# Second-layer feed-forward pipeline: new placement of the hidden-row mean and squared-deviation steps on VectorE and ScalarE

A Trainium2 kernel in raw Bass, reviewed for correctness before it was run.

## The reference

~~~python
import numpy as np
import jax
import jax.numpy as jnp
def _softmax(x, axis=-1):
    return jax.nn.softmax(x, axis=axis)
def _gelu(x):
    return jax.nn.gelu(x, approximate=True)
def _silu(x):
    return jax.nn.silu(x)
def _sigmoid(x):
    return jax.nn.sigmoid(x)
def _layernorm(x, axis=-1, eps=1e-05):
    m = jnp.mean(x, axis=axis, keepdims=True)
    v = jnp.var(x, axis=axis, keepdims=True)
    return (x - m) / jnp.sqrt(v + eps)
def _scatter_add(tgt, idx, src, axis=0):
    return tgt.at[idx].add(src)
def _segment_sum(src, seg, n):
    return jax.ops.segment_sum(src, seg, n)
kernel_name = 'mk_recurrent_d2_jaxref_r8_d0f701'
def setup_inputs(seed: int=0):
    np.random.seed(seed)
    _w = jnp.asarray
    def _L0_attn_setup():
        import jax, jax.numpy as jnp
        import numpy as np
        B, S, DIN = (2, 256, 256)
        HQ, HKV, DH = (16, 1, 128)
        key = jax.random.key(seed)
        ks = jax.random.split(key, 9)
        sc_in = 1.0 / np.sqrt(DIN)
        sc_o = 1.0 / np.sqrt(HQ * DH)
        return {'q': jax.random.normal(ks[0], (B, S, DIN), dtype=jnp.float32), 'Wq': jax.random.normal(ks[1], (DIN, HQ * DH), dtype=jnp.float32) * sc_in, 'bq': jnp.zeros((HQ * DH,), dtype=jnp.float32), 'Wk': jax.random.normal(ks[2], (DIN, HKV * DH), dtype=jnp.float32) * sc_in, 'bk': jnp.zeros((HKV * DH,), dtype=jnp.float32), 'Wv': jax.random.normal(ks[3], (DIN, HKV * DH), dtype=jnp.float32) * sc_in, 'bv': jnp.zeros((HKV * DH,), dtype=jnp.float32), 'Wo': jax.random.normal(ks[4], (HQ * DH, DIN), dtype=jnp.float32) * sc_o, 'bo': jnp.zeros((DIN,), dtype=jnp.float32)}
    _L0_attn_in = _L0_attn_setup()
    def _L0_ffn_setup():
        import jax, jax.numpy as jnp
        import numpy as np
        from jax import lax
        E = 64
        H = 256
        I = 88
        G = 8
        TOPK_GROUP = 4
        K = 8
        B, S = (2, 256)
        N = B * S
        CAP = 2 * N * K // E
        SCALE = 2.5
        def _route(x, router_weight, e_bias):
            logits = x.astype(jnp.float32) @ router_weight.astype(jnp.float32).T
            scores = jax.nn.sigmoid(logits)
            sc = scores + e_bias
            n = x.shape[0]
            group_scores = lax.top_k(sc.reshape(n, G, E // G), 2)[0].sum(-1)
            grp_idx = lax.top_k(group_scores, TOPK_GROUP)[1]
            group_mask = jnp.zeros((n, G), jnp.float32).at[jnp.arange(n)[:, None], grp_idx].set(1.0)
            score_mask = jnp.repeat(group_mask, E // G, axis=1)
            masked = jnp.where(score_mask > 0, sc, 0.0)
            topk_idx = lax.top_k(masked, K)[1]
            topk_w = jnp.take_along_axis(scores, topk_idx, axis=1)
            topk_w = topk_w / (topk_w.sum(-1, keepdims=True) + 1e-20)
            return (topk_idx, topk_w * SCALE)
        def _moe_experts(x, topk_idx, topk_w, w_gate, w_up, w_down):
            n = x.shape[0]
            flat_e = topk_idx.reshape(-1)
            rows = jnp.repeat(jnp.arange(n), K)
            oh = jax.nn.one_hot(flat_e, E, dtype=jnp.int32)
            pos = jnp.cumsum(oh, axis=0) - oh
            pos = jnp.take_along_axis(pos, flat_e[:, None], axis=1)[:, 0]
            valid = (pos < CAP).astype(x.dtype)
            p = jnp.minimum(pos, CAP - 1)
            buf = jnp.zeros((E, CAP, H), x.dtype).at[flat_e, p].add(x[rows] * valid[:, None])
            g = jnp.einsum('ech,ehi->eci', buf, w_gate)
            u = jnp.einsum('ech,ehi->eci', buf, w_up)
            y = jnp.einsum('eci,eih->ech', jax.nn.silu(g) * u, w_down)
            y_tok = y[flat_e, p] * (topk_w.reshape(-1) * valid)[:, None]
            return jnp.zeros((n, H), x.dtype).at[rows].add(y_tok)
        def _shared_mlp(x, sh_gate, sh_up, sh_down):
            return jax.nn.silu(x @ sh_gate) * (x @ sh_up) @ sh_down
        key = jax.random.key(seed)
        ks = jax.random.split(key, 9)
        f32 = jnp.float32
        return {'hidden_states': jax.random.normal(ks[0], (B, S, H), f32), 'router_weight': jax.random.normal(ks[1], (E, H), f32) * (2.0 / H) ** 0.5, 'e_bias': jnp.zeros((E,), f32), 'w_gate': jax.random.normal(ks[2], (E, H, I), f32) * (1.0 / H) ** 0.5, 'w_up': jax.random.normal(ks[3], (E, H, I), f32) * (1.0 / H) ** 0.5, 'w_down': jax.random.normal(ks[4], (E, I, H), f32) * (1.0 / I) ** 0.5, 'sh_gate': jax.random.normal(ks[5], (H, I), f32) * (1.0 / H) ** 0.5, 'sh_up': jax.random.normal(ks[6], (H, I), f32) * (1.0 / H) ** 0.5, 'sh_down': jax.random.normal(ks[7], (I, H), f32) * (1.0 / I) ** 0.5}
    _L0_ffn_in = _L0_ffn_setup()
    def _L1_attn_setup():
        import jax, jax.numpy as jnp
        import numpy as np
        HIDDEN = 256
        NUM_HEADS = 16
        NUM_KV_HEADS = 4
        HEAD_DIM = HIDDEN // NUM_HEADS
        Q_PER_KV = NUM_HEADS // NUM_KV_HEADS
        GROUP_SIZE = (Q_PER_KV + 2) * HEAD_DIM
        TOTAL_PROJ = NUM_KV_HEADS * GROUP_SIZE
        SEQ, BATCH = (256, 2)
        key = jax.random.key(seed)
        k1, k2, k3 = jax.random.split(key, 3)
        x = jax.random.normal(k1, (SEQ, BATCH, HIDDEN), dtype=jnp.float32)
        weight_qkv = jax.random.normal(k2, (TOTAL_PROJ, HIDDEN), dtype=jnp.float32) * 0.02
        weight_proj = jax.random.normal(k3, (HIDDEN, NUM_HEADS * HEAD_DIM), dtype=jnp.float32) * 0.02
        return {'x': x, 'weight_qkv': weight_qkv, 'weight_proj': weight_proj}
    _L1_attn_in = _L1_attn_setup()
    def _L1_ffn_setup():
        import jax, jax.numpy as jnp
        import numpy as np
        EPS = 1e-06
        Q_B = 128.0
        def layer_norm(x):
            mean = jnp.mean(x, axis=-1, keepdims=True)
            var = jnp.var(x, axis=-1, keepdims=True)
            return (x - mean) / jnp.sqrt(var + EPS)
        def absmax_quant(x):
            gamma = jnp.max(jnp.abs(x), axis=-1, keepdims=True)
            x_hat = jnp.clip(x * Q_B / gamma, -Q_B + EPS, Q_B - EPS)
            return x_hat * gamma / Q_B
        def ternarize_weights(w):
            gamma = jnp.mean(jnp.abs(w))
            return jnp.sign(jnp.round(w / (gamma + EPS))) * gamma
        def bitlinear(x, w):
            xn = layer_norm(x)
            x_hat = xn + jax.lax.stop_gradient(absmax_quant(xn) - xn)
            w_hat = w + jax.lax.stop_gradient(ternarize_weights(w) - w)
            return jnp.einsum('bsd,od->bso', x_hat, w_hat)
        key = jax.random.key(seed)
        k1, k2, k3 = jax.random.split(key, 3)
        B, S, D = (4, 256, 256)
        x = jax.random.normal(k1, (B, S, D), dtype=jnp.float32)
        w_fc = jax.random.normal(k2, (4 * D, D), dtype=jnp.float32) / np.sqrt(D)
        w_proj = jax.random.normal(k3, (D, 4 * D), dtype=jnp.float32) / np.sqrt(4 * D)
        return {'x': x, 'w_fc': w_fc, 'w_proj': w_proj}
    _L1_ffn_in = _L1_ffn_setup()
    _d = {'L0_attn_q': _L0_attn_in['q'], 'L0_attn_Wq': _L0_attn_in['Wq'], 'L0_attn_bq': _L0_attn_in['bq'], 'L0_attn_Wk': _L0_attn_in['Wk'], 'L0_attn_bk': _L0_attn_in['bk'], 'L0_attn_Wv': _L0_attn_in['Wv'], 'L0_attn_bv': _L0_attn_in['bv'], 'L0_attn_Wo': _L0_attn_in['Wo'], 'L0_attn_bo': _L0_attn_in['bo'], 'L0_ffn_router_weight': _L0_ffn_in['router_weight'], 'L0_ffn_e_bias': _L0_ffn_in['e_bias'], 'L0_ffn_w_gate': _L0_ffn_in['w_gate'], 'L0_ffn_w_up': _L0_ffn_in['w_up'], 'L0_ffn_w_down': _L0_ffn_in['w_down'], 'L0_ffn_sh_gate': _L0_ffn_in['sh_gate'], 'L0_ffn_sh_up': _L0_ffn_in['sh_up'], 'L0_ffn_sh_down': _L0_ffn_in['sh_down'], 'L1_attn_weight_qkv': _L1_attn_in['weight_qkv'], 'L1_attn_weight_proj': _L1_attn_in['weight_proj'], 'L1_ffn_w_fc': _L1_ffn_in['w_fc'], 'L1_ffn_w_proj': _L1_ffn_in['w_proj']}
    _x0 = _d['L0_attn_q']
    _d['L0_attn_q'] = jax.random.normal(jax.random.fold_in(jax.random.key(seed), 1), (2, 1024, 256), dtype=_x0.dtype)
    del _x0
    return _d
def reference(L0_attn_q, L0_attn_Wq, L0_attn_bq, L0_attn_Wk, L0_attn_bk, L0_attn_Wv, L0_attn_bv, L0_attn_Wo, L0_attn_bo, L0_ffn_router_weight, L0_ffn_e_bias, L0_ffn_w_gate, L0_ffn_w_up, L0_ffn_w_down, L0_ffn_sh_gate, L0_ffn_sh_up, L0_ffn_sh_down, L1_attn_weight_qkv, L1_attn_weight_proj, L1_ffn_w_fc, L1_ffn_w_proj):
    def _L0_attn_ref(q, Wq, bq, Wk, bk, Wv, bv, Wo, bo):
        import jax, jax.numpy as jnp
        import numpy as np
        B, S, DIN = (2, 256, 256)
        HQ, HKV, DH = (16, 1, 128)
        r = HQ // HKV
        lead = q.shape[:-1]
        k_lin = (q @ Wk + bk).reshape(*lead, HKV, DH)
        v_lin = (q @ Wv + bv).reshape(*lead, HKV, DH)
        qx = jnp.swapaxes(v_lin, -3, -2)
        kx = jnp.repeat(jnp.swapaxes(k_lin, -3, -2), r, axis=-3)
        vx = jnp.repeat(qx, r, axis=-3)
        scores = jnp.einsum('...jd,...id->...ji', qx, kx) / DH
        attn = jax.nn.softmax(scores, axis=-1)
        out = jnp.einsum('...jk,...kd->...jd', attn, vx)
        out = jnp.swapaxes(out, -3, -2).reshape(*lead, HQ * DH)
        return out @ Wo + bo
    def _L0_ffn_ref(hidden_states, router_weight, e_bias, w_gate, w_up, w_down, sh_gate, sh_up, sh_down):
        import jax, jax.numpy as jnp
        import numpy as np
        from jax import lax
        E = 64
        H = 256
        I = 88
        G = 8
        TOPK_GROUP = 4
        K = 8
        B, S = (2, 256)
        N = B * S
        CAP = 2 * N * K // E
        SCALE = 2.5
        def _route(x, router_weight, e_bias):
            logits = x.astype(jnp.float32) @ router_weight.astype(jnp.float32).T
            scores = jax.nn.sigmoid(logits)
            sc = scores + e_bias
            n = x.shape[0]
            group_scores = lax.top_k(sc.reshape(n, G, E // G), 2)[0].sum(-1)
            grp_idx = lax.top_k(group_scores, TOPK_GROUP)[1]
            group_mask = jnp.zeros((n, G), jnp.float32).at[jnp.arange(n)[:, None], grp_idx].set(1.0)
            score_mask = jnp.repeat(group_mask, E // G, axis=1)
            masked = jnp.where(score_mask > 0, sc, 0.0)
            topk_idx = lax.top_k(masked, K)[1]
            topk_w = jnp.take_along_axis(scores, topk_idx, axis=1)
            topk_w = topk_w / (topk_w.sum(-1, keepdims=True) + 1e-20)
            return (topk_idx, topk_w * SCALE)
        def _moe_experts(x, topk_idx, topk_w, w_gate, w_up, w_down):
            n = x.shape[0]
            flat_e = topk_idx.reshape(-1)
            rows = jnp.repeat(jnp.arange(n), K)
            oh = jax.nn.one_hot(flat_e, E, dtype=jnp.int32)
            pos = jnp.cumsum(oh, axis=0) - oh
            pos = jnp.take_along_axis(pos, flat_e[:, None], axis=1)[:, 0]
            valid = (pos < CAP).astype(x.dtype)
            p = jnp.minimum(pos, CAP - 1)
            buf = jnp.zeros((E, CAP, H), x.dtype).at[flat_e, p].add(x[rows] * valid[:, None])
            g = jnp.einsum('ech,ehi->eci', buf, w_gate)
            u = jnp.einsum('ech,ehi->eci', buf, w_up)
            y = jnp.einsum('eci,eih->ech', jax.nn.silu(g) * u, w_down)
            y_tok = y[flat_e, p] * (topk_w.reshape(-1) * valid)[:, None]
            return jnp.zeros((n, H), x.dtype).at[rows].add(y_tok)
        def _shared_mlp(x, sh_gate, sh_up, sh_down):
            return jax.nn.silu(x @ sh_gate) * (x @ sh_up) @ sh_down
        orig_shape = hidden_states.shape
        x = hidden_states.reshape(-1, H)
        topk_idx, topk_w = _route(x, router_weight, e_bias)
        moe_out = _moe_experts(x, topk_idx, topk_w.astype(x.dtype), w_gate, w_up, w_down)
        out = moe_out + _shared_mlp(x, sh_gate, sh_up, sh_down)
        return out.reshape(orig_shape)
    def _L1_attn_ref(x, weight_qkv, weight_proj):
        import jax, jax.numpy as jnp
        import numpy as np
        HIDDEN = 256
        NUM_HEADS = 16
        NUM_KV_HEADS = 4
        HEAD_DIM = HIDDEN // NUM_HEADS
        Q_PER_KV = NUM_HEADS // NUM_KV_HEADS
        GROUP_SIZE = (Q_PER_KV + 2) * HEAD_DIM
        TOTAL_PROJ = NUM_KV_HEADS * GROUP_SIZE
        SEQ, BATCH = (256, 2)
        seq, batch, hidden = x.shape
        q_size = Q_PER_KV * HEAD_DIM
        qkv = x.reshape(-1, hidden) @ weight_qkv.T
        qkv = qkv.reshape(-1, NUM_KV_HEADS, GROUP_SIZE)
        q = qkv[:, :, :q_size].reshape(seq, batch, NUM_HEADS, HEAD_DIM)
        k = qkv[:, :, q_size:q_size + HEAD_DIM].reshape(seq, batch, NUM_KV_HEADS, HEAD_DIM)
        v = qkv[:, :, q_size + HEAD_DIM:].reshape(seq, batch, NUM_KV_HEADS, HEAD_DIM)
        k = jnp.repeat(k, Q_PER_KV, axis=2)
        v = jnp.repeat(v, Q_PER_KV, axis=2)
        q = q.transpose(1, 2, 0, 3)
        k = k.transpose(1, 2, 0, 3)
        v = v.transpose(1, 2, 0, 3)
        scale = 1.0 / np.sqrt(HEAD_DIM)
        scores = jnp.einsum('bhqd,bhkd->bhqk', q, k) * scale
        causal = jnp.tril(jnp.ones((seq, seq), dtype=bool))
        scores = jnp.where(causal, scores, jnp.float32(-jnp.inf))
        probs = jax.nn.softmax(scores, axis=-1)
        attn = jnp.einsum('bhqk,bhkd->bhqd', probs, v)
        attn = attn.transpose(2, 0, 1, 3).reshape(seq * batch, NUM_HEADS * HEAD_DIM)
        out = attn @ weight_proj.T
        return out.reshape(seq, batch, hidden)
    def _L1_ffn_ref(x, w_fc, w_proj):
        import jax, jax.numpy as jnp
        import numpy as np
        EPS = 1e-06
        Q_B = 128.0
        def layer_norm(x):
            mean = jnp.mean(x, axis=-1, keepdims=True)
            var = jnp.var(x, axis=-1, keepdims=True)
            return (x - mean) / jnp.sqrt(var + EPS)
        def absmax_quant(x):
            gamma = jnp.max(jnp.abs(x), axis=-1, keepdims=True)
            x_hat = jnp.clip(x * Q_B / gamma, -Q_B + EPS, Q_B - EPS)
            return x_hat * gamma / Q_B
        def ternarize_weights(w):
            gamma = jnp.mean(jnp.abs(w))
            return jnp.sign(jnp.round(w / (gamma + EPS))) * gamma
        def bitlinear(x, w):
            xn = layer_norm(x)
            x_hat = xn + jax.lax.stop_gradient(absmax_quant(xn) - xn)
            w_hat = w + jax.lax.stop_gradient(ternarize_weights(w) - w)
            return jnp.einsum('bsd,od->bso', x_hat, w_hat)
        h = bitlinear(x, w_fc)
        h = jax.nn.gelu(h, approximate=False)
        return bitlinear(h, w_proj)
    x = L0_attn_q
    xn = _layernorm(x, axis=-1)
    s = _L0_attn_ref(xn, L0_attn_Wq, L0_attn_bq, L0_attn_Wk, L0_attn_bk, L0_attn_Wv, L0_attn_bv, L0_attn_Wo, L0_attn_bo)
    g = _silu(_L0_ffn_ref(xn, L0_ffn_router_weight, L0_ffn_e_bias, L0_ffn_w_gate, L0_ffn_w_up, L0_ffn_w_down, L0_ffn_sh_gate, L0_ffn_sh_up, L0_ffn_sh_down))
    x = x + s * g
    xn = _layernorm(x, axis=-1)
    s = _L1_attn_ref(xn, L1_attn_weight_qkv, L1_attn_weight_proj)
    g = _silu(_L1_ffn_ref(xn, L1_ffn_w_fc, L1_ffn_w_proj))
    x = x + s * g
    return x
_drawn_inputs = setup_inputs
def setup_inputs(seed=0):
    import zlib
    import numpy as np
    out = dict(_drawn_inputs(seed))
    spreads = {'L0_attn_bq': (0.0, 0.1),
     'L0_attn_bk': (0.0, 0.8),
     'L0_attn_bv': (0.0, 0.1),
     'L0_attn_bo': (0.0, 0.1),
     'L0_ffn_e_bias': (0.0, 0.292)}
    factors = {'L0_attn_Wk': 8.0, 'L0_attn_Wv': 4.295}
    for name, (base, spread) in spreads.items():
        noise = np.random.default_rng([zlib.crc32(name.encode()), seed]).standard_normal(out[name].shape)
        drawn = base * np.exp(spread * noise) if base else spread * noise
        out[name] = jnp.asarray(drawn.astype(out[name].dtype))
    for name, factor in factors.items():
        out[name] = (out[name] * factor).astype(out[name].dtype)
    return out
~~~

## The kernel before

This version passed the check below.

Parts that the change does not touch are left out, as marked.

~~~python
from contextlib import ExitStack
import concourse.bass as bass
from concourse import mybir
F32 = mybir.dt.float32
F16 = mybir.dt.float16
I32 = mybir.dt.int32
ACT = mybir.ActivationFunctionType
ALU = mybir.AluOpType
AX = mybir.AxisListType
P = 128
BATCH, SEQ, D = 2, 1024, 256
NTOK = BATCH * SEQ
NT = NTOK // P
KH = D // P
HQ, DH = 16, 128
NE, FF, TOPK, GROUPS, TOPG = 64, 88, 8, 8, 4
PER_G = NE // GROUPS
CAP = 128
ROUTE_SCALE = 2.5
NH1, NKV1, HD1 = 16, 4, 16
REP1 = NH1 // NKV1
GS1 = (REP1 + 2) * HD1
QKV1 = NKV1 * GS1
FF1 = 4 * D
QB = 128.0
EPS_LN, EPS_Q = 1e-5, 1e-6
SA, SB = 8, 16
GE = 16
NGE = NE // GE
BIG, SENTINEL = 3.0e38, -3.0e38
SKIP = 1.0e6
XR = 7
WG = 2
WR = 3
YS = 4
EARLY = 2
LATE = 4
STEPS = 4
BESIDE = (NT - EARLY - LATE) * STEPS
POOL_T0 = 10
SUM_AT, TERN_AT = 16, (22, 30, 38, 46)
SC = 4
NP = NT // 2
GT = 2
PREP = 11
ORDER = [p + NP * i for p in range(NP) for i in range(2)]
# ... lines 47 to 49 left out
GATE_AT = (4, 6, 8)
MOMENTS_AT = 15
LATE_STEPS = [(i, step) for i in range(NT - LATE, NT) for step in range(STEPS)]
NEWTON, ROW_STEPS = 11, 8
RSQRT_SEED = 1597463007.0
WSCALE = 256.0
def build(nc, q, Wk, bk, Wv, bv, Wo, bo, rw, eb, wg, wu, wd, sg, su, sd, wqkv, wpo, wfc, wpj, out):
    x_v = q.rearrange("b (t p) d -> p (b t) d", p=P)
    out_v = out.rearrange("b (t p) d -> p (b t) d", p=P)
    tok_d = nc.dram_tensor("tok_d", (NTOK + P, D + NE), F32, kind="Internal").ap()
    acc_d = [nc.dram_tensor(f"acc_d{i}", (NTOK + P, D), F32, kind="Internal").ap() for i in range(2)]
    slot_d = nc.dram_tensor("slot_d", (NE * CAP,), F32, kind="Internal").ap()
    tok_v = tok_d.rearrange("(t p) d -> p t d", p=P)
    acc_v = [a.rearrange("(t p) d -> p t d", p=P) for a in acc_d]
    with ExitStack() as ctx:
        def sb(name, shape, dt=F32):
            return ctx.enter_context(nc.sbuf_tensor(name, shape, dt))
        def sem(name):
            return ctx.enter_context(nc.semaphore(name))
        two = [ctx.enter_context(nc.psum_tensor(f"two{i}", [P, 1024], F32)) for i in range(4)]
# ... lines 70 to 121 left out
        A = sb("A", [P, 8192])
# ... lines 123 to 129 left out
        F = sb("F", [P, 15104])
# ... lines 131 to 142 left out
        H = F[:, 8192:10752].bitcast(F16)
# ... lines 144 to 178 left out
        W = sb("W", [P, 8192])
# ... lines 180 to 425 left out
        def _(sc):
# ... lines 427 to 514 left out
            shared_out(3)
            for t in range(EARLY):
                for step_ in range(STEPS):
                    attention_step(t, step_)
            def prepare(j):
                sc.wait_ge(prep_ps, j + 1)
                b = bk_(2 + j % 2)
                if j < 4:
                    ins = sc.activation(wfcT[:, j // 2, 512 * (j % 2):512 * (j % 2) + 512], b, ACT.Copy)
                elif j < 8:
                    ins = sc.activation(wpjT[:, 2 * (j - 4):2 * (j - 4) + 2, :],
                                        b.rearrange("p (k n) -> p k n", k=2), ACT.Copy)
                elif j == 8:
                    ins = sc.activation(wpoT[:, :, :], b.rearrange("p (k n) -> p k n", k=KH), ACT.Copy)
                else:
                    ins = sc.activation(wqT_hi[:, j - 9, :], b[:, 0:QKV1], ACT.Copy, scale=WSCALE)
                ins.then_inc(prep_ready, 1)
            def turn(n):
                sc.wait_ge(xgT_ps, n + 1)
                if n >= 2:
                    sc.wait_ge(gu_ps, n - 1)
                sc.activation(xgT[n % 2], bk_(2)[:, 0:D].rearrange("p (k n) -> p k n", k=KH), ACT.Copy)\
                    .then_inc(xgT_ready, 1)
            turn(0)
            for n in range(NE):
                if n + 1 < NE:
                    turn(n + 1)
                sc.wait_ge(gu_ps, n + 1)
                if n >= 2:
                    sc.wait_ge(hT_ready, n - 1)
                sc.activation(eth[n % 2], bk_(6 + n % 2)[0:FF, 0:CAP], ACT.Tanh, scale=0.5).then_inc(gtanh_ready, 1)
                if beside(n):
                    attention_step(*beside(n))
                if n == SUM_AT - 2:
                    sc.wait_ge(ld_w1, 32)
                    for m, w in enumerate((wfc_s, wpj_s)):
                        sc.activation(tern_tmp, w.rearrange("p c d -> p (c d)"), ACT.Abs,
                                      accum_out=gsum[:, m:m + 1]).then_inc(gsum_ready, 1)
                        sc.wait_ge(gsum_ready, m + 1)
                if n == SUM_AT:
                    sc.wait_ge(gw_ps, 1)
                    sc.activation(gwv[:, :], bk_(3)[:, 0:2], ACT.Copy, scale=1.0 / (FF1 * D)).then_inc(gw_ready, 1)
            def gate(p):
                sc.wait_ge(acc_ready, p + 1)
                if p >= 2:
                    sc.wait_ge(x1_ready, p - 1)
                sc.activation(tg[p % 2], pair(xn, p), ACT.Tanh, scale=0.5).then_inc(gate_ready, 1)
            def high_q(p):
                sc.wait_ge(qT_ps, p + 1)
                if p:
                    sc.wait_ge(fc_ps, GT * p)
                sc.activation(qT_hi, bk_(0).rearrange("p (q k n) -> p q k n", q=GT, k=KH), ACT.Copy).then_inc(qT_hi_ready, 1)
            def take_qkv(p):
                sc.wait_ge(scale_ready, 2 * p + 2)
                sc.wait_ge(qkv_ps, p + 1)
                if p >= 2:
                    sc.wait_ge(att_ready, p - 1)
                sc.activation(qkv1[p % 2], bk_(1)[:, 0:QKV1].rearrange("p (g c) -> p g c", g=NKV1), ACT.Copy,
                              scale=kvscale[p % 2][:, 1:2]).then_inc(qkv_ready, 1)
                sc.activation(kv0[p % 2], bk_(1)[:, QKV1:512].rearrange("p (g c) -> p g c", g=NKV1), ACT.Copy,
                              scale=kvscale[p % 2][:, 0:1]).then_inc(qkv_ready, 1)
            def gelu(n):
                q_ = n % GT
                sc.wait_ge(scale_ready, 2 * (n // GT) + 2)
                sc.wait_ge(fc_ps, n + 1)
                if n >= 2 * GT:
                    sc.wait_ge(lo_ready, n - 2 * GT + 1)
                sc.activation(hid[n // GT % 2][:, q_, :], two[1][:, :], ACT.Gelu, scale=fcscale[n // GT % 2][:, q_:q_ + 1],
                              accum_out=hsum[:, q_:q_ + 1]).then_inc(gelu_ready, 1)
            def square(n):
                q_ = n % GT
                sc.wait_ge(nmean_ready, n // GT + 1)
                sc.activation(sq[q_], hid[n // GT % 2][:, q_, :], ACT.Square, bias=nmean[:, q_:q_ + 1], scale=1.0,
                              accum_out=ssq[:, q_:q_ + 1]).then_inc(sq_ready, 1)
            def high(n):
                sc.wait_ge(clip_ready, n + 1)
                if n >= GT:
                    sc.wait_ge(hT1_ps, n - GT + 1)
                sc.activation(hi16[n % GT], hid[n // GT % 2][:, n % GT, :], ACT.Copy).then_inc(hi_ready, 1)
            def take_hT(n):
                sc.wait_ge(hT1_ps, n + 1)
                if n >= 2:
                    sc.wait_ge(z_ps, n - 1)
                sc.activation(hiT[n % 2], bk_(4).bitcast(F16), ACT.Copy).then_inc(hT1_ready, 1)
                sc.activation(loT[n % 2], bk_(5).bitcast(F16), ACT.Copy).then_inc(hT1_ready, 1)
            def own_value(p):
                if p:
                    sc.wait_ge(attT_ps, p)
                sc.activation(att_h[0], heads(kv0[p % 2][:, :, HD1:2 * HD1]), ACT.Copy).then_inc(att0_ready, 1)
            def half_tanh(p):
                sc.wait_ge(dif_ready, p + 1)
                sc.activation(td[:, :], dif[:, :], ACT.Tanh, scale=0.5 / HD1 ** 0.5).then_inc(td_ready, 1)
            def take_attT(p):
                sc.wait_ge(attT_ps, p + 1)
                sc.activation(attT, bk_(6).rearrange("p (s k n) -> p s k n", s=2, k=KH), ACT.Copy).then_inc(attT_ready, 1)
            def take_s1(p):
                sc.wait_ge(s1_ps, p + 1)
                if p >= 2:
                    sc.wait_ge(out_ready, GT * (p - 1))
                sc.wait_ge(zhalf_ready, p + 1)
                for q_ in range(GT):
                    ins = sc.activation(s1[p % 2][:, q_, :], bk_(6)[:, D * q_:D * q_ + D], ACT.Copy,
                                        scale=zhalf[p % 2][:, q_:q_ + 1])
                ins.then_inc(s1_ready, 1)
            def gate2(p):
                sc.wait_ge(z_ps, GT * p + GT)
                for q_ in range(GT):
                    sc.activation(tz[:, q_, :], bk_(7)[:, D * q_:D * q_ + D], ACT.Tanh, scale=zhalf[p % 2][:, q_:q_ + 1])\
                        .then_inc(ztanh_ready, 1)
            for k, (t, step_) in enumerate(LATE_STEPS):
                if k < PREP:
                    prepare(k)
                attention_step(t, step_)
                if k in GATE_AT:
                    gate(GATE_AT.index(k))
            high_q(0)
            take_qkv(0)
            for q_ in range(GT):
                gelu(q_)
            high_q(1)
            for p in range(NP + 2):
                if p < NP:
                    for q_ in range(GT):
                        square(GT * p + q_)
                    own_value(p)
                    half_tanh(p)
                if 1 <= p <= NP:
                    take_s1(p - 1)
                if p >= 2:
                    gate2(p - 2)
                if p + 1 < NP:
                    take_qkv(p + 1)
                    for q_ in range(GT):
                        gelu(GT * (p + 1) + q_)
                if p + 2 < NP:
                    high_q(p + 2)
                if p + 3 < NP:
                    gate(p + 3)
                if 1 <= p <= NP:
                    take_hT(GT * (p - 1))
                if p < NP:
                    take_attT(p)
                if 1 <= p <= NP:
                    take_hT(GT * (p - 1) + 1)
                if p < NP:
                    for q_ in range(GT):
                        high(GT * p + q_)
        @block.vector
        def _(ve):
            step = [0]
            def mark(ins):
                step[0] += 1
                ins.then_inc(dve, 1)
                return step[0]
            def then(ins):
                ve.wait_ge(dve, mark(ins))
            def centre(c):
                cols = slice(4 * c, 4 * c + 4)
                ve.wait_ge(ln1_std, c + 1)
                then(ve.reciprocal(rstd[:, cols], rstd[:, cols]))
                for t in range(4 * c, 4 * c + 4):
                    ve.tensor_scalar(xn[:, t, :], x[:, t, :], mv[:, t, 0:1], rstd[:, t:t + 1], ALU.subtract, ALU.mult)\
                        .then_inc(xn_ready, 1)
            for c in range(4):
                ve.wait_ge(ld_x[c], 16)
                for t in range(4 * c, 4 * c + 4):
                    last = mark(ve.bn_stats(st[:, t, :], x[:, t, :]))
                ve.wait_ge(dve, last)
                for t in range(4 * c, 4 * c + 4):
                    last = mark(ve.bn_aggr(mv[:, t, :], st[:, t, :]))
                ve.wait_ge(dve, last)
                ve.tensor_scalar(rstd[:, 4 * c:4 * c + 4], mv[:, 4 * c:4 * c + 4, 1], EPS_LN, None, ALU.add).then_inc(ln1_var, 1)
                if c:
                    centre(c - 1)
            centre(3)
            ve.wait_ge(ld_w0, 6 * 16)
            ve.tensor_scalar(bks[:, :], bkc[:, :], 1.0 / DH, None, ALU.mult).then_inc(bks_ready, 1)
            def shared_product(c):
                ve.wait_ge(stanh_ready, c + 1)
                then(ve.scalar_tensor_tensor(out=sh_a, in0=sh_t, scalar=1.0, in1=bk_(0)[0:FF, :], op0=ALU.add, op1=ALU.mult))
                if c >= 2:
                    ve.wait_ge(sdn_ps, 2 * (c - 1))
                ve.tensor_tensor(sh_h[c % 2], sh_a, bk_(1)[0:FF, :], ALU.mult).then_inc(shT_ready, 1)
            def flat(a):
                return a.rearrange("p t e -> p (t e)")
            ve.wait_ge(tanh_ready, 2)
            then(ve.tensor_scalar(flat(s_sig), flat(s_sig), 0.5, 0.5, ALU.mult, ALU.add))
            then(ve.tensor_tensor(s_sc, s_sig, eb_b[:, :].unsqueeze(1).to_broadcast([P, NT, NE]), ALU.add))
            sc_g = flat(s_sc).rearrange("p (g j) -> p g j", j=PER_G)
            mark(ve.tensor_tensor(t_hi1, sc_g[:, :, 0:4], sc_g[:, :, 4:8], ALU.max))
            then(ve.tensor_tensor(t_lo1, sc_g[:, :, 0:4], sc_g[:, :, 4:8], ALU.min))
            mark(ve.tensor_tensor(t_hi2, t_hi1[:, :, 0:2], t_hi1[:, :, 2:4], ALU.max))
            mark(ve.tensor_tensor(t_m2, t_hi1[:, :, 0:2], t_hi1[:, :, 2:4], ALU.min))
            then(ve.tensor_tensor(t_l2, t_lo1[:, :, 0:2], t_lo1[:, :, 2:4], ALU.max))
            then(ve.tensor_tensor(t_lo2, t_m2, t_l2, ALU.max))
            mark(ve.tensor_tensor(t_hi3, t_hi2[:, :, 0:1], t_hi2[:, :, 1:2], ALU.max))
            mark(ve.tensor_tensor(t_m3, t_hi2[:, :, 0:1], t_hi2[:, :, 1:2], ALU.min))
            then(ve.tensor_tensor(t_l3, t_lo2[:, :, 0:1], t_lo2[:, :, 1:2], ALU.max))
            then(ve.tensor_tensor(t_lo3, t_m3, t_l3, ALU.max))
            ve.wait_ge(consts, 1)
            then(ve.tensor_tensor(gsp[:, :, 0:GROUPS], t_hi3.rearrange("p (t g) j -> p t (g j)", t=NT),
                                  t_lo3.rearrange("p (t g) j -> p t (g j)", t=NT), ALU.add))
            for t in range(NT):
                last = mark(ve.max(mx8[:, t, :], gsp[:, t, 0:GROUPS]))
            ve.wait_ge(dve, last)
            then(ve.tensor_copy(rep8[:, :, 0:TOPG], mx8[:, :, 0:TOPG]))
            for t in range(NT):
                last = mark(ve.match_replace(gr[:, t, :], rep8[:, t, :], gsp[:, t, :], BIG))
            ve.wait_ge(dve, last)
            then(ve.tensor_scalar(gmask[:, :, :], gr[:, :, 0:GROUPS], BIG / 2, None, ALU.is_ge))
            then(ve.tensor_tensor(flat(s_masked).rearrange("p (g j) -> p g j", j=PER_G), sc_g,
                                  gmask[:, :, :].rearrange("p t g -> p (t g)").unsqueeze(2)
                                  .to_broadcast([P, NT * GROUPS, PER_G]), ALU.mult))
            then(ve.tensor_scalar(flat(s_masked), flat(s_masked), 0.0, None, ALU.add))
            for t in range(NT):
                last = mark(ve.max(mx8[:, t, :], s_masked[:, t, :]))
            ve.wait_ge(dve, last)
            for t in range(NT):
                last = mark(ve.match_replace(s_rep[:, t, :], mx8[:, t, :], s_masked[:, t, :], BIG))
            ve.wait_ge(dve, last)
            then(ve.tensor_scalar(sel16, s_rep.rearrange("p t e -> p e t"), BIG / 2, None, ALU.is_ge))
            ve.tensor_tensor_scan(cum16.rearrange("p e t -> p (e t)"), keep16.rearrange("p e t -> p (e t)"),
                                  sel16.rearrange("p e t -> p (e t)"), 0.0, ALU.mult, ALU.add).then_inc(sel_ready, 1)
            ve.wait_ge(kv_ready, 8)
            then(ve.tensor_scalar(flat(s_sel), flat(s_rep), BIG / 2, None, ALU.is_ge))
            shared_product(0)
            ve.wait_ge(pos_ps, 1)
            pos = two[3][:, :].rearrange("p (e t) -> p t e", t=NT)
            mark(ve.tensor_copy(pos_i, pos))
            then(ve.scalar_tensor_tensor(out=s_sel, in0=pos, scalar=float(CAP), in1=s_sel, op0=ALU.is_lt,
                                         op1=ALU.mult))
            mark(ve.tensor_scalar(flat(a_i), flat(pos_i), 4, None, ALU.logical_shift_right))
            then(ve.tensor_scalar(flat(b_i), flat(pos_i), SB - 1, None, ALU.bitwise_and))
            mark(ve.scalar_tensor_tensor(out=a16, in0=s_sel, scalar=-128.0, in1=a_i, op0=ALU.mult, op1=ALU.add))
            then(ve.tensor_copy(b16, b_i))
            def top(t):
                ve.wait_ge(sc_ps, t + 1)
                ve.tensor_reduce(nmax[:, t:t + 1], two[2][:, :], AX.X, ALU.max, negate=True).then_inc(nmax_ready, 1)
            def take_projected(t):
                ve.wait_ge(wo_ps, t + 1)
                ve.scalar_tensor_tensor(out=s0[:, ORDER[t], :], in0=bk_(1)[:, 0:D], scalar=rinv[:, t:t + 1], in1=bo_b[:, :],
                                        op0=ALU.mult, op1=ALU.add).then_inc(s0_ready, 1)
            def attention_step(t, step):
                if step == 0 and t:
                    take_projected(t - 1)
                elif step == 1 and t + 1 < NT:
                    top(t + 1)
                elif step == 2:
                    ve.wait_ge(pT_ps, 2 * t + 2)
                    if t >= 2:
                        ve.wait_ge(o_ps, t - 1)
                    ve.tensor_copy(probT[t % 2][:, 4:8, :], bk_(0).rearrange("p (i j) -> p i j", i=4)).then_inc(pT_dve, 1)
                elif step == 3:
                    ve.wait_ge(probs_ready, t + 1)
                    then(ve.tensor_scalar(rsum[:, t:t + 1], rsum[:, t:t + 1], 2.0, None, ALU.mult))
                    then(ve.reciprocal(rinv[:, t:t + 1], rsum[:, t:t + 1]))
            for a in range(SA):
                ins = ve.tensor_scalar(hot_a[:, :, :, a], a16, float(a - 128), None, ALU.is_equal)
            ins.then_inc(hot_a_ready, 1)
            shared_product(1)
            for b in range(SB):
                ins = ve.tensor_scalar(flat(hot_b[:, b, :, :]), flat(b16), float(b), None, ALU.is_equal)
            ins.then_inc(hot_ready, 1)
            shared_product(2)
            then(ve.scalar_tensor_tensor(out=s_w, in0=s_rep, scalar=BIG / 2, in1=s_sig, op0=ALU.is_ge, op1=ALU.mult))
            then(ve.tensor_reduce(den[:, :], s_w, AX.X, ALU.add))
# ... lines 781 to 848 left out
                    ins = ve.tensor_scalar(y.bitcast(I32), i_, -1.0, RSQRT_SEED, ALU.mult, ALU.add)
                elif k % 3 == 2:
                    ins = ve.tensor_tensor(t_, y, y, ALU.mult)
                elif k % 3 == 0:
                    ins = ve.scalar_tensor_tensor(out=t_, in0=t_, scalar=-0.5, in1=v, op0=ALU.mult, op1=ALU.mult)
                else:
                    ins = ve.scalar_tensor_tensor(out=y, in0=t_, scalar=1.5, in1=y, op0=ALU.add, op1=ALU.mult)
                newton_at[0] = mark(ins)
            def silu(p):
                ve.wait_ge(gate_ready, p + 1)
                ve.scalar_tensor_tensor(out=tg[p % 2], in0=tg[p % 2], scalar=1.0, in1=pair(xn, p), op0=ALU.add, op1=ALU.mult)\
                    .then_inc(silu_ready, 1)
            def moments(p):
                ve.wait_ge(x1_ready, p + 1)
                for q_ in range(GT):
                    last = mark(ve.bn_stats(st1[:, q_, :], x[:, p + NP * q_, :]))
                ve.wait_ge(dve, last)
                for q_ in range(GT):
                    last = mark(ve.bn_aggr(mv1[:, q_, :], st1[:, q_, :]))
                ve.wait_ge(dve, last)
                var = mv1[:, :, 1]
                mark(ve.tensor_scalar(nv[:, 0:GT], var, EPS_LN, None, ALU.add))
                then(ve.tensor_scalar(nv[:, GT:2 * GT], var, 1.0 + EPS_Q, EPS_Q * EPS_LN, ALU.mult, ALU.add))
            row_at = [0]
            def quantise(k, p):
                xp = xq[p % 2]
                if k == 0:
                    if p >= 2:
                        ve.wait_ge(qT_ps, p - 1)
                elif k not in (1, 6):
                    ve.wait_ge(dve, row_at[0])
                if k < 2:
                    ins = ve.tensor_scalar(xp[:, k, :], x[:, p + NP * k, :], mv1[:, k, 0:1], None, ALU.subtract)
                elif k == 2:
                    ins = ve.tensor_reduce(amax[:, :], xp, AX.X, ALU.max, apply_absolute_value=True)
                elif k == 3:
                    ins = ve.reciprocal(qscale[:, :], amax[:, :])
                elif k == 4:
                    ins = ve.tensor_scalar(qscale[:, :], qscale[:, :], QB, None, ALU.mult)
                elif k < 7:
                    q_ = k - 5
                    ins = ve.tensor_scalar(xp[:, q_, :], xp[:, q_, :], qscale[:, q_:q_ + 1], QB, ALU.mult, ALU.min)
                else:
                    ve.tensor_scalar(xp, xp, -QB, None, ALU.max).then_inc(xq_ready, 1)
                    return
                row_at[0] = mark(ins)
            def scales_and_rows(p, cols):
                for k in range(NEWTON):
                    newton(k, cols)
                    if k < ROW_STEPS and p < NP:
                        quantise(k, p)
                    elif ROW_STEPS <= k < ROW_STEPS + GT and 4 <= p:
                        silu2(GT * (p - 4) + k - ROW_STEPS)
                ve.wait_ge(dve, newton_at[0])
            def product_scales(p):
                if p >= 2:
                    ve.wait_ge(qkv_ready, 2 * (p - 1))
                    ve.wait_ge(gelu_ready, GT * (p - 1))
                ve.scalar_tensor_tensor(out=kvscale[p % 2][:, :], in0=amax[:, :], scalar=1.0 / (QB * WSCALE),
                                        in1=ny[:, 0:GT], op0=ALU.mult, op1=ALU.mult).then_inc(scale_ready, 1)
                ve.scalar_tensor_tensor(out=fcscale[p % 2][:, :], in0=amax[:, :], scalar=gwc[:, 0:1], in1=ny[:, GT:2 * GT],
                                        op0=ALU.mult, op1=ALU.mult).then_inc(scale_ready, 1)
            def low_q(p):
                ve.wait_ge(qT_hi_ready, p + 1)
                ve.tensor_tensor(qT_lo, bk_(0).rearrange("p (q k n) -> p q k n", q=GT, k=KH), qT_hi, ALU.subtract)\
                    .then_inc(qT_lo_ready, 1)
            def score_difference(p):
                ve.wait_ge(prod_ready, p + 1)
                ve.tensor_reduce(dif[:, :].rearrange("p (g r) -> p g r", r=REP1), pr, AX.X, ALU.add).then_inc(dif_ready, 1)
            def means(p):
                ve.wait_ge(gelu_ready, GT * p + GT)
                ve.tensor_scalar(nmean[:, :], hsum[:, :], -1.0 / FF1, None, ALU.mult).then_inc(nmean_ready, 1)
            def spreads(p):
                for q_ in range(GT):
                    ve.wait_ge(sq_ready, GT * p + q_ + 1)
                    mark(ve.tensor_reduce(nv[:, 3 * GT + q_:3 * GT + q_ + 1], sq[q_], AX.X, ALU.max))
                then(ve.tensor_scalar(nv[:, 2 * GT:3 * GT], ssq[:, :], 1.0 / FF1, EPS_Q, ALU.mult, ALU.add))
            def hidden_scales(p):
                mark(ve.tensor_scalar(hscale[:, :], ny[:, 3 * GT:], QB, None, ALU.mult))
                got = mark(ve.tensor_tensor(tmpc[:, :], nv[:, 3 * GT:], ny[:, 3 * GT:], ALU.mult))
                ve.wait_ge(dve, got - 1)
                mark(ve.tensor_tensor(hbias[:, :], hscale[:, :], nmean[:, :], ALU.mult))
                ve.wait_ge(dve, got)
                if p >= 2:
                    ve.wait_ge(ztanh_ready, GT * (p - 1))
                    ve.wait_ge(s1_ready, p - 1)
                ve.scalar_tensor_tensor(out=zhalf[p % 2][:, :], in0=tmpc[:, :], scalar=gwc[:, 1:2], in1=ny[:, 2 * GT:3 * GT],
                                        op0=ALU.mult, op1=ALU.mult).then_inc(zhalf_ready, 1)
            def quantise_hidden(p):
                rows = [hid[p % 2][:, q_, :] for q_ in range(GT)]
                ve.wait_ge(dve, step[0])
                for q_, h in enumerate(rows):
                    last = mark(ve.tensor_scalar(h, h, hscale[:, q_:q_ + 1], hbias[:, q_:q_ + 1], ALU.mult, ALU.add))
                ve.wait_ge(dve, last)
                for h in rows:
                    ve.tensor_scalar(h, h, QB, -QB, ALU.min, ALU.max).then_inc(clip_ready, 1)
            def silu2(n):
                p, q_ = n // GT, n % GT
                ve.wait_ge(ztanh_ready, GT * p + GT)
                if p:
                    ve.wait_ge(out_ready, GT * (p - 1) + q_ + 1)
                ve.scalar_tensor_tensor(out=zu[:, q_, :], in0=tz[:, q_, :], scalar=1.0, in1=bk_(7)[:, D * q_:D * q_ + D],
                                        op0=ALU.add, op1=ALU.mult).then_inc(zu_ready, 1)
            for k, (t, step_) in enumerate(LATE_STEPS):
                attention_step(t, step_)
                if k in GATE_AT:
                    silu(GATE_AT.index(k))
                if k == PREP:
                    for j in range(2):
                        low_weights(j)
                if k == MOMENTS_AT:
                    moments(0)
                    scales_and_rows(0, slice(0, 2 * GT))
                    product_scales(0)
            take_projected(NT - 1)
            low_q(0)
            moments(1)
            scales_and_rows(1, slice(0, 2 * GT))
            product_scales(1)
            low_q(1)
            for p in range(NP + 2):
                if p < NP:
                    means(p)
                if p + 2 < NP:
                    moments(p + 2)
                if p < NP:
                    score_difference(p)
                    spreads(p)
                    scales_and_rows(p + 2, slice(0, 4 * GT))
                    hidden_scales(p)
                if p + 2 < NP:
                    product_scales(p + 2)
                    low_q(p + 2)
                if p + 3 < NP:
                    silu(p + 3)
                if p < NP:
                    quantise_hidden(p)
                else:
                    for q_ in range(GT):
                        silu2(GT * (p - 2) + q_)
        @block.tensor
        def _(pe):
            pe.wait_ge(consts, 1)
            pe.wait_ge(ld_w0, 6 * 16)
            for k in range(KH):
                ins = pe.transpose(bk_(4)[:, NE * k:NE * k + NE], rw_s.rearrange("e (n k) -> e k n", k=KH)[:, k, :],
                                   ident[0:NE, 0:NE])
            ins.then_inc(rwT_ps, 1)
            def logits(t):
                pe.wait_ge(xT_ready, t + 1)
                for k in range(KH):
                    ins = pe.matmul(bk_(2 + t // 8)[:, NE * (t % 8):NE * (t % 8) + NE], xT[:, t, k, :], rwT[:, k, :],
                                    start=(k == 0), stop=(k == KH - 1))
                if t % 8 == 7:
                    ins.then_inc(logits_ps, 1)
            for t in range(NT):
                pe.wait_ge(xn_ready, t + 1)
                if t >= 2:
                    pe.wait_ge(xT_ready, t - 1)
                for k in range(KH):
                    ins = pe.transpose(bk_(t % 2)[:, P * k:P * k + P],
                                       xn[:, t, :].rearrange("p (n k) -> p k n", k=KH)[:, k, :], ident[:, :])
                ins.then_inc(xT_ps, 1)
                if t == 0:
                    pe.wait_ge(rwT_ready, 1)
                if t >= 1:
                    logits(t - 1)
            logits(NT - 1)
            def turn_v(c):
                pe.wait_ge(kv_ready, 2 * c + 2)
                if c >= 2:
                    pe.wait_ge(v_ready, c - 1)
                for t in range(4):
                    at = P * (4 * c + t)
                    ins = pe.transpose(bk_(c % 2)[:, P * t:P * t + P], vT[:, at:at + P], ident[:, :])
                ins.then_inc(vt_ps, 1)
            pe.wait_ge(xT_ready, NT)
            for c in range(4):
                if c >= 2:
                    pe.wait_ge(kv_ready, 2 * (c - 1))
                for b, w in ((4, Wk_s), (5, Wv_s)):
                    for k in range(KH):
                        ins = pe.matmul(bk_(b + 2 * (c % 2)), w[:, k, :], xT[:, 4 * c:4 * c + 4, k, :], start=(k == 0),
                                        stop=(k == KH - 1))
                    ins.then_inc(kv_ps, 1)
                if c:
                    turn_v(c - 1)
            turn_v(3)
            pe.wait_ge(ld_sh, 4 * 16)
            def shared_up(c):
                if c:
                    pe.wait_ge(shT_ready, c)
                for m in range(2):
                    for k in range(KH):
                        ins = pe.matmul(bk_(m)[0:FF, :], sgu[:, m, k, :], xT[:, SC * c:SC * c + SC, k, :], start=(k == 0),
                                        stop=(k == KH - 1))
                ins.then_inc(sgu_ps, 1)
            def shared_down(c):
                pe.wait_ge(shT_ready, c + 1)
                for j in range(2):
                    if c:
                        pe.wait_ge(sy_ready, 2 * (c - 1) + j + 1)
                    for i in range(2):
                        at = P * (2 * j + i)
                        ins = pe.matmul(bk_(2 + j)[:, D * i:D * i + D], sh_h[c % 2][:, at:at + P], sdn[:, :], start=True,
                                        stop=True)
                    ins.then_inc(sdn_ps, 1)
            def positions():
                pe.wait_ge(sel_ready, 1)
                pe.wait_ge(kv_ready, 8)
                for h in range(2):
                    es = slice(32 * h, 32 * h + 32)
                    pe.matmul(bk_(6 + h), before16[:, :], sel16[:, es, :].rearrange("p e t -> p (e t)"), start=True,
                              stop=False)
                    ins = pe.matmul(bk_(6 + h), ones16[:, :], cum16[:, es, :].rearrange("p e t -> p (e t)"), start=False,
                                    stop=True)
                ins.then_inc(pos_ps, 1)
            pe.wait_ge(v_ready, 4)
            for c in range(3):
                shared_up(c)
                if c == 0:
                    positions()
                else:
                    shared_down(c - 1)
            def score(t):
                if t:
                    pe.wait_ge(probs_ready, t)
                for h in range(2):
                    at = (ORDER[t] // NP) * SEQ + 512 * h
                    rows = slice(P * ORDER[t], P * ORDER[t] + P)
                    ins = pe.matmul(two[2][:, 512 * h:512 * h + 512], vT[:, rows], kT[:, at:at + 512],
                                    start=True, stop=True)
                ins.then_inc(sc_ps, 1)
            def turn_probs(t, h):
                pe.wait_ge(probs_ready, t + 1)
                if h:
                    pe.wait_ge(pT_act, t + 1)
                elif t:
                    pe.wait_ge(pT_dve, t)
                for i in range(4):
                    ins = pe.transpose(bk_(0)[:, P * i:P * i + P], probs[t % 2][:, 512 * h + P * i:512 * h + P * i + P],
                                       ident[:, :])
                ins.then_inc(pT_ps, 1)
            def project0(t):
                pe.wait_ge(oT_ready, t + 1)
                pe.matmul(bk_(1)[:, 0:D], oT[t % 2], WoS[:, :], start=True, stop=True).then_inc(wo_ps, 1)
            def attention_step(t, step):
                if step == 0:
                    turn_probs(t, 0)
                    if t:
                        project0(t - 1)
                elif step == 1 and t + 1 < NT:
                    score(t + 1)
                elif step == 2:
                    turn_probs(t, 1)
                elif step == 3:
                    pe.wait_ge(pT_act, t + 1)
# ... lines 1106 to 1289 left out
_INS = ["L0_attn_q", "L0_attn_Wk", "L0_attn_bk", "L0_attn_Wv", "L0_attn_bv", "L0_attn_Wo", "L0_attn_bo",
        "L0_ffn_router_weight", "L0_ffn_e_bias", "L0_ffn_w_gate", "L0_ffn_w_up", "L0_ffn_w_down", "L0_ffn_sh_gate",
        "L0_ffn_sh_up", "L0_ffn_sh_down", "L1_attn_weight_qkv", "L1_attn_weight_proj", "L1_ffn_w_fc", "L1_ffn_w_proj"]
def kernel(**inputs):
# ... lines 1294 to 1299 left out
    for name in _INS:
        a = _np.ascontiguousarray(inputs[name])
        arrays[f"in_{name}"] = a
        args.append(nc.dram_tensor(f"in_{name}", a.shape, _mybir.dt.from_np(a.dtype), kind="ExternalInput").ap())
    out = nc.dram_tensor("out_0", (BATCH, SEQ, D), F32, kind="ExternalOutput").ap()
# ... lines 1305 to 1308 left out
~~~

## The change

The second layer's hidden rows need a mean, then a sum and maximum of squared deviations, before they can be quantised. The change computes the mean and the squared deviations with their sum for pair p+1 one stage earlier. VectorE issues `means(p + 1)` just before `quantise_hidden(p)`, and ScalarE runs both `square` calls of pair p+1 while VectorE is still scaling and clipping pair p. Pair 0 gets its `means(0)` and squares ahead of the loop, so `spreads(p)` should find its inputs ready when an iteration starts.

~~~diff
--- before.py
+++ after.py
@@ -631,12 +631,12 @@
             take_qkv(0)
             for q_ in range(GT):
                 gelu(q_)
             high_q(1)
+            for q_ in range(GT):
+                square(q_)
             for p in range(NP + 2):
                 if p < NP:
-                    for q_ in range(GT):
-                        square(GT * p + q_)
                     own_value(p)
                     half_tanh(p)
                 if 1 <= p <= NP:
                     take_s1(p - 1)
@@ -656,8 +656,11 @@
                     take_attT(p)
                 if 1 <= p <= NP:
                     take_hT(GT * (p - 1) + 1)
                 if p < NP:
+                    for q_ in range(GT):
+                        if p + 1 < NP:
+                            square(GT * (p + 1) + q_)
                     for q_ in range(GT):
                         high(GT * p + q_)
         @block.vector
         def _(ve):
@@ -965,11 +968,10 @@
             moments(1)
             scales_and_rows(1, slice(0, 2 * GT))
             product_scales(1)
             low_q(1)
+            means(0)
             for p in range(NP + 2):
-                if p < NP:
-                    means(p)
                 if p + 2 < NP:
                     moments(p + 2)
                 if p < NP:
                     score_difference(p)
@@ -981,8 +983,10 @@
                     low_q(p + 2)
                 if p + 3 < NP:
                     silu(p + 3)
                 if p < NP:
+                    if p + 1 < NP:
+                        means(p + 1)
                     quantise_hidden(p)
                 else:
                     for q_ in range(GT):
                         silu2(GT * (p - 2) + q_)
~~~

## The check

The check is the build for the chip, then a run in the instruction-level simulator with its race detector on. The run must end, and the outputs must be finite and agree with the reference within bounds. The ways it can end:

A. it passes
B. a data race: two accesses to the same memory (SBUF, PSUM or DRAM) that nothing orders, a PSUM bank conflict among them
C. a semaphore race: a wait that different increments can meet, or an increment or clear that is not ordered with a wait and can change what the wait sees
D. deadlock or hang: instructions wait on each other for ever, whether the build finds the cycle, the simulator stops, or the run times out
E. NaN or inf turns up in an output or on the way
F. wrong values: finite, but they differ from the reference by more than the check allows
G. a read of memory that was never written or still holds another tile's data, or an access out of bounds
H. the build refuses the kernel: no space, an operand or instruction that the hardware rules do not allow, or a check of the builder such as low-precision accumulation
I. the chip stops the program with an error

## The review, before the run

**`nmean` (one buffer, VectorE writes).** It has two readers: `square` on ScalarE and `hbias` in `hidden_scales(p)` on VectorE.
- ScalarE: `spreads(p)` waits `sq_ready` at GT*p+1 and GT*p+2 before `means(p + 1)` issues, so both squares of pair p have finished reading.
- VectorE: `hbias` is marked, but nothing waits for that mark before `means(p + 1)`. The intervening waits include `qkv_ready`, `gelu_ready`, `qT_hi_ready` and `gate_ready`, and none of these derives from it. Previously `ve.wait_ge(dve, step[0])` in `quantise_hidden(p)` stood between them.
- What remains is a write after a read on one engine. The Trainium skill's TensorE page calls VectorE's queue strict FIFO. The stale case measured on its VectorE page is a read after a write, which this is not. Program order should suffice, but this place deserves the least trust.
- The value is right: `hidden_scales(p)` precedes `means(p + 1)`. Its read after `means(p)` is ordered through `nmean_ready`, `square` and `sq_ready`.

**`sq` and `ssq` (one set, ScalarE writes).** `square` of pair p+1 waits `nmean_ready` at p+2. `means(p + 1)` supplies that increment, after `spreads(p)` has ended in `then(...)`. Its wait covers both reductions of `sq` and the read of `ssq`. Neither is overwritten early. `square` never had another wait of its own.

**`hsum`.** `gelu` of pair p+2 overwrites it in ScalarE iteration p+1. `square` of pair p+1 stands earlier in program order and waits for `means(p + 1)`, which has read it. Safe.

**`hid`.** `square` of pair p+1 reads `hid[(p+1)%2]` while `quantise_hidden(p)` writes `hid[p%2]`, so the halves differ. The read after `gelu` is ordered by `gelu_ready`, `means`, `nmean_ready`. `gelu` of p+2 still waits `lo_ready`. `quantise_hidden(p+1)` comes after `spreads(p+1)` has waited for the squares.

**Orderings that leaned on the old position.**
- `own_value(p)` reads `kv0`, written earlier on ScalarE by `take_qkv(p)`. The wait in `square` of pair p, reached through the later `gelu(p)`, still precedes it.
- `score_difference(p+1)` overwrites `dif` after `half_tanh(p)`. `means(p + 1)` still waits for `gelu` of p+1, which follows `half_tanh(p)` on ScalarE, and this wait now comes earlier.
- ScalarE no longer learns from `nmean_ready` that `quantise_hidden(p)` ended. `high` still waits `clip_ready` to 2p+2 before the next iteration.

**Counts (GT=2, NP=8).** `means(0)` plus `means(p + 1)` for p=0..6 gives 8 increments of `nmean_ready`; the last square needs 8. Squares number 2+14=16, and the last `spreads` waits for 16. Both sides carry the guard `p + 1 < NP`, so the tail has no unmatched wait.

**Deadlock.** `means(p + 1)` needs `gelu_ready` at 2p+4. Those gelus precede the new squares and `high` in ScalarE iteration p, and their scales come from `product_scales(p+1)`, one VectorE iteration back or in the prologue. In the passing version they already preceded `high(p)`, so they cannot depend on its result. The squares wait on `means(p + 1)`, which precedes `quantise_hidden(p)` on VectorE, so placing them before `high(p)` closes no cycle. At p=0, `spreads(0)` uses squares issued before the loop. `means(1)` needs four gelus, two from the prologue and two from iteration 0. At p=7 both additions are skipped.

**PSUM, shapes, numerics.** No bank, matmul, operand shape or dtype changes. Each `nmean`, `ssq` and `sq` value is computed by the same operations from the same inputs. No location is read before its first write.

The one open suspicion is the VectorE read and rewrite of `nmean`, which in-order execution answers.

A 82%, B 9%, C 1%, D 4%, E 0.5%, F 2%, G 0.5%, H 0.5%, I 0.5%.

Forecast: A.

## The result

The version failed with a data race.

~~~text
RaceCondition: Single-core race (core 0)
WRITE(nmean) without proper synchronization with prior op READ(nmean) which is DVE instruction #569, but this WRITE is only synchronized with DVE instructions through #568.
Prior Instruction I-3424 : DVE TensorTensor wait:S[dve_seq]>=318 out=[dt.float32@hbias_set:[[2, 128], [1, 2]]] in=[dt.float32@hscale_set:[[2, 128], [1, 2]], dt.float32@nmean_set:[[2, 128], [1, 2]]] op=AluOpType.mult  update:S[dve_seq]++1
Current Instruction I-3436 : DVE TensorScalarPtr wait:S[gelu_ready]>=4 out=[dt.float32@nmean_set:[[2, 128], [1, 2]]] in=[dt.float32@hsum_set:[[2, 128], [1, 2]], -0.0009765625] op0=AluOpType.mult reverse0=False op1=AluOpType.bypass reverse1=False apply_transpose=False is_tensor_scalar_addr=False is_scalar_tensor_tensor=False is_tensor_tensor_scan=False negate_second_output=False  update:S[nmean_ready]++1
~~~

## The repair

A later version passed the same check. Against the failing version:

~~~diff
--- before.py
+++ after.py
@@ -914,18 +914,19 @@
             def low_q(p):
                 ve.wait_ge(qT_hi_ready, p + 1)
                 ve.tensor_tensor(qT_lo, bk_(0).rearrange("p (q k n) -> p q k n", q=GT, k=KH), qT_hi, ALU.subtract)\
                     .then_inc(qT_lo_ready, 1)
             def score_difference(p):
                 ve.wait_ge(prod_ready, p + 1)
                 ve.tensor_reduce(dif[:, :].rearrange("p (g r) -> p g r", r=REP1), pr, AX.X, ALU.add).then_inc(dif_ready, 1)
             def means(p):
                 ve.wait_ge(gelu_ready, GT * p + GT)
+                ve.wait_ge(dve, step[0])
                 ve.tensor_scalar(nmean[:, :], hsum[:, :], -1.0 / FF1, None, ALU.mult).then_inc(nmean_ready, 1)
             def spreads(p):
                 for q_ in range(GT):
                     ve.wait_ge(sq_ready, GT * p + q_ + 1)
                     mark(ve.tensor_reduce(nv[:, 3 * GT + q_:3 * GT + q_ + 1], sq[q_], AX.X, ALU.max))
                 then(ve.tensor_scalar(nv[:, 2 * GT:3 * GT], ssq[:, :], 1.0 / FF1, EPS_Q, ALU.mult, ALU.add))
             def hidden_scales(p):
                 mark(ve.tensor_scalar(hscale[:, :], ny[:, 3 * GT:], QB, None, ALU.mult))
                 got = mark(ve.tensor_tensor(tmpc[:, :], nv[:, 3 * GT:], ny[:, 3 * GT:], ALU.mult))
~~~

## Why

The write in the message is `means(1)`. It waits `gelu_ready` at 4, and `ve.wait_ge(gelu_ready, GT * p + GT)` with GT = 2 gives 4 only for p = 1. After the change that call stands in loop trip p = 0, just before `quantise_hidden(0)`. The read it collides with is the `hbias` product in `hidden_scales(0)`, the last such call before it in VectorE's order.

`hidden_scales` makes three marks in a row: `hscale`, then `tmpc` (kept as `got`), then `hbias`. The message shows the `hbias` product waiting `dve_seq` at 318. That is `ve.wait_ge(dve, got - 1)`, so `got` is 319 and the mark of `hbias` brings the count to 320. The next wait is `ve.wait_ge(dve, got)`. It stands after `hbias` in the code but reaches only as far as the mark of `tmpc`. This is the message's "only synchronized with DVE instructions through #568", while `hbias` is #569.

From there to `means(1)` VectorE issues `zhalf`, the two products of `product_scales(2)`, `low_q(2)` and `silu(3)`. At p = 0 their waits, and that of `means(1)`, are:
- `qkv_ready` at 2 and `gelu_ready` at 2;
- `qT_hi_ready` at 3;
- `gate_ready` at 4;
- `gelu_ready` at 4.

None of these increments follows from the completion of `hbias`. No `dve` wait reaches 320 before `nmean` is rewritten, so the read and the overwrite are ordered only by their place in one engine's queue. The race detector does not accept that.

In the version before, `means(1)` stood at the top of trip p = 1, after `quantise_hidden(0)`. That function begins with `ve.wait_ge(dve, step[0])`. Neither `product_scales`, `low_q` nor `silu` marks, so `step[0]` was then the mark of `hbias`. The wait was needed for reading `hbias`, and it also protected `nmean`. Moving `means` in front of `quantise_hidden` took the write out from under it.

The repair adds `ve.wait_ge(dve, step[0])` inside `means`, before the write. `step[0]` is read when the instruction is built, and in `means(1)` it equals the mark of `hbias`, 320. The detector's wording shows that it counts every DVE instruction up to the awaited one as finished, so the read is covered. For `means(2)` to `means(7)` the last mark before the call is again the one of `hbias` in the same trip. In `means(0)` the wait concerns only earlier VectorE work. It can close no cycle, because it waits only for marks already issued on the same queue.

The repair is one line and nothing else in its diff changes. It is a cure and not a silencing: a real completion wait now separates the read from the write, and the early placement of `means` and `square` is kept. The later version passed, so the remainder of the move, the `sq`, `ssq`, `hsum` and `hid` reuse included, raised no further objection.

The new wait has the same target as the one that opens `quantise_hidden` for p up to 6, since `means` does not mark. Placing `means(p + 1)` after that existing wait might serve as well (not run). The evidence does not say whether the failing version would have produced wrong values, since the race is the only outcome shown.

## On a chip

Harm on a chip is not shown, and by the skill's pages it looks unlikely: they call VectorE's queue strict FIFO, and their measured same-engine hazard is a read after a write, which one intervening DVE op removes. Here the hazard is a write after a read, with five VectorE operations between the two at p = 0 and only `zhalf` between them at p = 6. This rests on the skill's VectorE and TensorE pages and the code; no page measures this case.

## The review in hindsight

The review found the very place, called it the one that "deserves the least trust", and even named the lost wait: "Previously `ve.wait_ge(dve, step[0])` in `quantise_hidden(p)` stood between them." It then chose another letter.

The step that went wrong is "Program order should suffice", repeated as "which in-order execution answers". That argues about the chip, but the check runs a race detector, and whether the detector credits queue order on one engine was assumed. The strict FIFO statement speaks of how instructions proceed through the queue and does not say that the detector takes it as an ordering. The kernel's own style pointed the other way, since `mark`, `then` and `ve.wait_ge(dve, ...)` order VectorE instructions against one another throughout.

The list of intervening waits left out `ve.wait_ge(dve, got)`, which comes after the `hbias` mark and reaches only as far as the mark of `tmpc`, one instruction short. The omission did not change the finding: the review had already said, rightly, that "nothing waits for that mark before `means(p + 1)`". The rest of the review, its counts and the absence of a cycle included, agrees with the repaired version passing.

## What to carry to other kernels

When an instruction moves earlier on its own engine, list every wait it used to stand behind and ask which buffers that wait protected besides its evident purpose. Here the race detector refused queue order alone when VectorE overwrote a buffer that an earlier VectorE instruction reads, so look for a completion wait, direct or through another engine, that covers that read. Compare the awaited count with the reader's own mark, because a wait placed after the reader may still reach only the instructions before it.
